# A change to a kernel

A Trainium2 kernel in raw Bass. Each change is traced through the code before it is run; then its result is given, and at the end why.

## The inputs

From the reference program:

~~~python
kernel_name = 'mk_cond_resid_d4_seqx_r8_5b4a4c'
~~~

The reference program's inputs, by name, type and shape:

~~~text
x: float32 [8, 128, 512]
itok_B_0_15: int32 [8]
itok_B_0_7: int32 [8]
itok_B_0_4: int32 [8]
itok_B_2_6: int32 [8]
L0_cond_weight: float32 [16, 512, 512]
L1_cond_W: float32 [512, 512]
L1_cond_Wr: float32 [8, 512]
L1_cond_A: float32 [8, 16, 512]
L1_cond_B: float32 [8, 512, 16]
L2_cond_weight: float32 [512, 512]
L2_cond_bias: float32 [512]
L2_cond_lora_A: float32 [5, 512, 32]
L2_cond_lora_B: float32 [512, 32]
L3_cond_W_gate: float32 [1376, 512]
L3_cond_W_up: float32 [1376, 512]
L3_cond_W_down: float32 [512, 1376]
L3_cond_A_gate: float32 [1, 16, 16, 512]
L3_cond_B_gate: float32 [1, 16, 1376, 16]
L3_cond_A_up: float32 [1, 16, 16, 512]
L3_cond_B_up: float32 [1, 16, 1376, 16]
L3_cond_A_down: float32 [1, 16, 16, 1376]
L3_cond_B_down: float32 [1, 16, 512, 16]
~~~

## The kernel

This version passes the check below. Parts that the changes do not touch are left out, as marked.

~~~python
from contextlib import ExitStack
import concourse.bass as bass
from concourse import mybir
F32 = mybir.dt.float32
F32R = mybir.dt.float32r
I32 = mybir.dt.int32
U32 = mybir.dt.uint32
ALU = mybir.AluOpType
ACT = mybir.ActivationFunctionType
AX_X = mybir.AxisListType.X
P = 128
B, S, D = 8, 128, 512
C = D // P
T = B * S
H = 2
HB = B // H
HT = T // H
# ... lines 18 to 21 left out
RG = 2 * R
FC = 11
LANG_BIAS = 5.0
SCALING1 = 2.0
SCALING = 0.5
BANK = 512
KC = C - 1
# ... lines 29 to 34 stand in the diff
    with ctx:
        base = (nc.sbuf_base + 31) // 32 * 32
        def at(name, off, shape, dt=F32):
            return nc.alloc_sbuf_tensor_at(name, [P, *shape], dt, offset=base + off)
        KB = 1024
        o_xf, o_xb, o_act = 0, 16 * KB, 48 * KB
        o_xa = o_act
# ... lines 42 to 44 left out
        o_wgu = 136 * KB
        o_raw = o_wgu + 16 * KB
        o_slot2 = o_raw + 16 * KB
        o_bst = o_slot2 + 8 * KB
        o_tp = o_bst + 8 * KB
        o_ad = o_tp + 8 * KB
        o_misc = o_ad + 11 * KB
        x_f = at("x_f", o_xf, [B, C, S])
        xa = at("xa", o_xa, [2, C, T], F32R)
        xb = at("xb", o_xb, [2, C, T], F32R)
# ... lines 55 to 69 left out
        a2_hl = at("a2_hl", o_ad, [B, C, 2, R2], F32R)
        b2_raw = at("b2_raw", o_bst + 5 * KB, [D])
        b2_st = at("b2_st", o_slot2, [D], F32R)
        uv = at("uv", o_w0 + 16 * KB, [T], F32R)
# ... lines 74 to 93 stand in the diff
            for k in shape:
                n *= k
            t = at(name, m[0], shape, dt)
# ... lines 97 to 107 stand in the diff
        lo_rows16 = own("lo_rows16", [1])
# ... lines 109 to 114 stand in the diff
        logits = own("logits", [HB, E])
        top_v = own("top_v", [HB, 8])
        top_i = own("top_i", [HB, 8], U32)
# ... lines 118 to 123 left out
        bank = [ctx.enter_context(nc.psum_tensor(f"bank{i}", [P, BANK], F32)) for i in range(8)]
        def sem(name):
            return ctx.enter_context(nc.semaphore(name))
        x_in = [sem(f"x_in{b}") for b in range(B)]
        w0c_in = [sem(f"w0c_in{c}") for c in range(C)]
        w0_in = [[sem(f"w0_in{i}_{k}") for k in range(KC)] for i in range(W0_RING)]
        aw1_in, b1_in, lang_in = sem("aw1_in"), sem("b1_in"), sem("lang_in")
# ... lines 131 to 137 stand in the diff
        out_sent = sem("out_sent")
        const_step, ident_ready, masks_ready, iota_ready = (sem(n) for n in (
            "const_step", "ident_ready", "masks_ready", "iota_ready"))
        t3_zeroed, td_zeroed = sem("t3_zeroed"), sem("td_zeroed")
        td_sel_step, td_banks_zeroed = sem("td_sel_step"), sem("td_banks_zeroed")
        x0_hi, x0_lo, aw1_split = sem("x0_hi"), sem("x0_lo"), sem("aw1_split")
        w0_raw_used, l0_tm, l0_tr = sem("w0_raw_used"), sem("l0_tm"), sem("l0_tr")
        l1_tm, l1_tr = sem("l1_tm"), sem("l1_tr")
# ... lines 146 to 151 stand in the diff
        w12_hi, gap_exp, hg_hi = sem("w12_hi"), sem("gap_exp"), sem("hg_hi")
        x_hi, t2_hi, t3_copied, t3_hi = sem("x_hi"), sem("t2_hi"), sem("t3_copied"), sem("t3_hi")
# ... lines 154 to 160 stand in the diff
            "w12_lo", "router_step", "gap_ready", "h_gated_ready"))
        hg_lo, x_sum, x_lo = sem("hg_lo"), sem("x_sum"), sem("x_lo")
# ... lines 163 to 169 stand in the diff
            return 8 * (l - 1) + C * h + o
        def thin1_bank(h, j):
            return bank[4 + j if h == 0 else j]
# ... lines 173 to 193 left out
        def t3_block(h, g, par):
            rows = slice(64 * par, 64 * par + 64)
# ... lines 196 to 204 stand in the diff
            src = bank[2 + h][rows, 0:2 * S].rearrange("p (q s) -> p q s", s=S)
            return dst[:, :, par], src
        DOWN_PIECES = [(o, slice(h * HT, (h + 1) * HT)) for h in range(H) for o in range(C)][:-1]
        DOWN_PIECES += [(C - 1, slice(first, first + 2 * S)) for first in (T - 4 * S, T - 2 * S)]
# ... lines 209 to 217 stand in the diff
            def ids_of(src, last):
                _, ids = nc.values_load_multi_w_load_instructions(
                    src[0:1, 0:B], engines=[mybir.EngineType.SP], min_val=0, max_val=last,
# ... lines 221 to 244 left out
            for o in range(C):
                sp.dma_start(w1_raw[:, o], w1[:, o]).then_inc(w1_in[o], 16)
            sp.dma_start(b1_raw[:], b1).then_inc(b1_in, 16)
            sp.wait_ge(w0_raw_used, 6)
            sp.wait_ge(w0_lo, KC * 6)
            sp.dma_start(w2_raw[:], w2).then_inc(w2_in, 16)
            for b in range(B):
# ... lines 252 to 286 stand in the diff
            for i, (o, cols) in enumerate(DOWN_PIECES):
                sp.wait_ge(x3_sum, i + 1)
                sp.dma_start(out[o, :, cols].rearrange("p (b s) -> p b s", s=S), x_f_tokens(o, cols)).then_inc(out_sent, 16)
            sp.wait_ge(out_sent, 16 * len(DOWN_PIECES))
        @block.gpsimd
        def _(pool):
# ... lines 293 to 298 left out
            for b in range(1, B):
# ... lines 300 to 303 left out
                pool.tensor_tensor(xa[:, 1, 1:C, cols], x_f[:, b, 1:C],
                                   xa[:, 0, 1:C, cols].bitcast(F32), ALU.subtract).then_inc(x0_lo, 1)
                if b == 2:
                    pool.wait_ge(aw1_in, 16)
                    pool.tensor_copy(aw1_hl[:, :, 0], aw1_raw[:]).then_inc(aw1_split, 1)
                    pool.wait_ge(aw1_split, 1)
                    pool.tensor_tensor(aw1_hl[:, :, 1], aw1_raw[:], aw1_hl[:, :, 0].bitcast(F32),
# ... lines 311 to 316 stand in the diff
            for g in range(2):
                for j in range(HB):
                    rows = slice(32 * j, 32 * j + 32)
                    first = 64 * (j % 2)
# ... lines 321 to 330 stand in the diff
                pool.tensor_copy(td_sel[rows, j // 2, first:first + 64],
                                 sel_raw[rows, 3 * P:3 * P + 64]).then_inc(td_sel_step, 1)
# ... lines 333 to 338 stand in the diff
            def high(dst, src):
                return act.activation(dst, src, ACT.Copy)
            def split_hi(name):
                s, n = split_source[name]
                act.wait_ge(s, n)
                raw, hi, _ = split_views(name)
                high(hi, raw).then_inc(w12_hi, 1)
# ... lines 346 to 398 left out
            def t2_uv_high(h):
                act.wait_ge(l2_tm, h + 1)
                high(uv[0:2 * R2, h * HT:(h + 1) * HT], bank[h][0:2 * R2]).then_inc(t2_uv_hi, 1)
# ... lines 402 to 414 stand in the diff
            t2_high(0)
# ... lines 416 to 424 stand in the diff
                act.wait_ge(l3_tm, h + 1)
                high(t3_sb[:, h], bank[h][:, 0:S]).then_inc(t3_copied, 1)
            def t3_high(h):
                act.wait_ge(t3_done, h + 1)
                act.wait_ge(t3_zeroed, 1)
# ... lines 430 to 447 stand in the diff
            def td_high(h):
                act.wait_ge(td_done, h + 1)
                act.wait_ge(td_zeroed, 1)
                for par in range(2):
# ... lines 452 to 485 stand in the diff
            def low(dst, src, hi):
                return dve.tensor_tensor(dst, src, hi.bitcast(F32), ALU.subtract)
            def split_lo(name):
                raw, hi, lo = split_views(name)
# ... lines 490 to 576 left out
            def x_add(l, h, o):
                n = number(l, h, o)
                dst = x_f_tokens(o, slice(h * HT, (h + 1) * HT))
                dve.wait_ge(main_done, n + 1)
                if l == 1:
                    ins = dve.tensor_tensor(dst, by_batch(bank[4 + n % 4][:]), dst, ALU.add)
                else:
                    ins = dve.scalar_tensor_tensor(out=dst, in0=by_batch(bank[4 + n % 4][:]), scalar=bias_sb[:, o:o + 1],
                                                   in1=dst, op0=ALU.add, op1=ALU.add)
                ins.then_inc(x_sum, 1)
            def x_low(l, h, o):
                cols = slice(h * HT, (h + 1) * HT)
                xs = xa if l == 1 else xb
                dve.wait_ge(x_hi, number(l, h, o) + 1)
                low(by_batch(xs[:, 1, o, cols]), x_f_tokens(o, cols), by_batch(xs[:, 0, o, cols])).then_inc(x_lo, 1)
# ... lines 592 to 599 left out
            def residual(l, h, between):
                for o in range(C + 1):
                    if o < C:
                        x_add(l, h, o)
                    if o > 0:
                        x_low(l, h, o - 1)
                        if between:
                            split_lo(between.pop(0))
# ... lines 608 to 614 left out
            def t2_uv_low(h):
                cols = slice(h * HT, (h + 1) * HT)
                dve.wait_ge(t2_uv_hi, h + 1)
                low(uv[2 * R2:4 * R2, cols], bank[h][0:2 * R2], uv[0:2 * R2, cols]).then_inc(t2_uv_lo, 1)
            def t2_low(h):
                cols = slice(h * HT, (h + 1) * HT)
                dve.wait_ge(masks_ready, 1)
                dve.wait_ge(t2_hi, h + 1)
# ... lines 623 to 645 stand in the diff
                for i, (g, par) in enumerate(T3_BLOCKS):
                    dst, src = t3_block(h, g, par)
                    dve.wait_ge(t3_hi, 4 * h + i + 1)
# ... lines 649 to 674 stand in the diff
                for par in range(2):
                    dst, src = td_block(h, par)
                    dve.scalar_tensor_tensor(out=dst, in0=dst.bitcast(F32), scalar=hi_lo[64 * par:64 * par + 64, 0:1],
                                             in1=src, op0=ALU.mult, op1=ALU.add).then_inc(td_lo, 1)
            def x3_add(i):
                o, cols = DOWN_PIECES[i]
                dst = x_f_tokens(o, cols)
# ... lines 682 to 711 stand in the diff
                act_low(PIECES - C + k)
            for k in range(C, len(DOWN_PIECES)):
                x3_add(k)
        @block.tensor
        def _(pe):
            def transposes(dst, srcs):
                for k, src in enumerate(srcs):
                    ins = pe.transpose(dst[:, k * P:(k + 1) * P], src, ident[:])
# ... lines 720 to 770 left out
            def split_product(dst, w_hi, w_lo, x, h, start, stop, cols=None):
                if cols is None:
                    cols = slice(h * HT, (h + 1) * HT)
                pe.matmul(dst, w_hi, x[0][:, cols], start=start, stop=False)
                pe.matmul(dst, w_hi, x[1][:, cols], start=False, stop=False)
                return pe.matmul(dst, w_lo, x[0][:, cols], start=False, stop=stop)
# ... lines 777 to 845 left out
            def sum_ranks(h):
                pe.wait_ge(t3_copied, h + 1)
                if h == 1:
                    pe.wait_ge(t3_lo, 4)
                for g in range(2):
                    for q in range(2):
# ... lines 852 to 905 stand in the diff
                                        act_f[:, fc, b * S:(b + 1) * S], start=(fc == 0), stop=(fc == FC - 1))
                    if fc == FC - 1:
                        ins.then_inc(td_tm, 1)
            def down_main(i, first, end):
                f, tokens = act_piece(i)
# ... lines 911 to 917 stand in the diff
                o, cols = DOWN_PIECES[i]
                for first in range(cols.start, cols.stop, 2 * S):
                    pair_cols = slice(first, first + 2 * S)
                    dst = down_bank(o, cols)[:, first - cols.start:first - cols.start + 2 * S]
                    ins = pe.matmul(dst, bd_st[:, first // (2 * S), o * P:(o + 1) * P],
                                    td_st[:, pair_cols], start=False, stop=(pair_cols.stop == cols.stop))
                ins.then_inc(down_done, 1)
            def spread_ranks(h):
                pe.wait_ge(td_copied, h + 1)
                for q in range(2):
                    ins = pe.matmul(bank[2 + h][:, q * S:(q + 1) * S], td_sel[:, q], td_sb[:, h], start=True,
                                    stop=True)
                ins.then_inc(td_done, 1)
            pe.wait_ge(ad_in, 16 * B)
# ... lines 932 to 941 stand in the diff
                first, end = (0, C) if h == 0 else (C, len(DOWN_PIECES))
                if f < FC - 1:
                    down_main(i, first, end).then_inc(act_used, 1)
                else:
                    for k in range(first, end):
                        ins = down_main(i, k, k + 1)
# ... lines 948 to 954 stand in the diff
                    pe.wait_ge(td_sel_step, 1 + HB)
                    for half in range(H):
# ... lines 957 to 1015 left out
~~~

## The check

Each version is built for the chip and then run in the instruction-level simulator with its race detector on. The run must end, and the outputs must be finite and agree with the reference within bounds. A version can fail by a data race, a semaphore race, a deadlock, NaN or inf, wrong values, a read of memory that it has not written, or a refusal by the build. The simulator fills memory that was never written with NaN and refuses most reads of bytes that still belong to an earlier tile.

## Change 1, to the kernel above

~~~diff
--- before.py
+++ after.py
@@ -29,6 +29,8 @@
 WARM_UP = 9
 W0_RING = 3
 ACT_RING = 8
+PAIRS = FC // 2
+A11, A12, A22, S1, S2, S3, S4 = range(7)
 def bass_four_residual_layers(nc, xT, ids0, ids1, ids2, ids3, w0, w1, aw1, b1, w2, a2, b2, bias2,
                               wgu, agu, sel, bgu, wd, ad, bd, out):
     ctx = ExitStack()
@@ -74,20 +76,28 @@
         t2_st = at("t2_st", o_w0 + 12 * KB, [T], F32R)
         agu_raw = at("agu_raw", o_w0 + 8 * KB, [B, C, RG])
         t3_sb = at("t3_sb", o_w0, [H, S])
-        t3_sel = at("t3_sel", o_ad + 8 * KB, [2, 2, P])
+        t3_sel = at("t3_sel", o_act + 68 * KB, [2, 2, P])
         t3_st = at("t3_st", o_tp, [2, T], F32R)
-        bgu_raw = [at(f"bgu_raw{i}", o_raw + i * 4 * KB, [B // 2, 2, P]) for i in range(2)]
-        wgu_raw = [at(f"wgu_raw{i}", o_raw + (8 + i * 4) * KB, [C, 2, P]) for i in range(2)]
+        bgu_raw = [at(f"bgu_raw{i}", o_slot2 + (4 - 4 * i) * KB, [B // 2, 2, P]) for i in range(2)]
         bgu_st = [at(f"bgu_st{i}", o_bst + i * 4 * KB, [B // 2, 2, P], F32R) for i in range(2)]
-        wgu_hl = [at(f"wgu_hl{i}", o_wgu + i * 8 * KB, [2, C, 2, P], F32R) for i in range(2)]
-        act_f = at("act_f", o_act, [FC, T])
-        act_hl = [at(f"act_hl{i}", o_xb + i * 4 * KB, [2, HT], F32R) for i in range(ACT_RING)]
+        wgu_hl = at("wgu_hl", o_wgu, [2, C, 2, P], F32R)
+        wgu_raw = [at(f"wgu_raw{i}", o_raw + i * 4 * KB, [C, 2, P]) for i in range(4)]
+        xt = [at(f"xt{i}", o_xa + i * 8 * KB, [2, 2, HT], F32R) for i in range(3)]
+        tx = [at(f"tx{i}", o_act + (52 + 4 * i) * KB, [HB, 2, S]) for i in range(4)]
+        s_tmp = at("s_tmp", o_ad + 6 * KB, [4, 2, P])
+        part = [[at(f"part{g}_{k}", o_act + (72 + 8 * g + 2 * k) * KB, [HT]) for k in range(4)] for g in range(2)]
+        act_f = at("act_f", o_act + 24 * KB, [FC, T])
         ad_raw = at("ad_raw", o_ad, [B, FC, R])
-        td_st = at("td_st", o_slot2 + 4 * KB, [T], F32R)
-        td_sb = at("td_sb", o_wgu, [H, S])
+        td_st = at("td_st", o_act + 68 * KB, [T], F32R)
+        td_sb = at("td_sb", o_wgu + 12 * KB, [H, S])
         td_sel = at("td_sel", o_ad + 10 * KB, [2, P])
-        bd_raw = at("bd_raw", o_raw, [B // 2, D])
+        bd_raw = at("bd_raw", o_tp, [B // 2, D])
         bd_st = at("bd_st", o_bst, [B // 2, D], F32R)
+        wd_raw = at("wd_raw", o_raw, [C, FC, P])
+        wd_hl = at("wd_hl", o_xb, [FC, 2, C, P], F32R)
+        act_hl = [at(f"act_hl{i}", off, [2, HT], F32R) for i, off in enumerate(
+            [o_act + 12 * KB, o_act + 16 * KB, o_act + 20 * KB, o_wgu, o_wgu + 4 * KB, o_wgu + 8 * KB,
+             o_act + 72 * KB, o_act + 76 * KB])]
         m = [o_misc]
         def own(name, shape, dt=F32):
             n = 4
@@ -97,11 +107,7 @@
             m[0] += (n + 31) // 32 * 32
             return t
         ident = own("ident", [P])
-        wd_raw = [own(f"wd_raw{i}", [FC, P]) for i in range(3)]
-        wd_raw += wd_raw[0:1]
-        w1_raw = at("w1_raw", m[0] - 11 * KB, [C, C, P])
-        wd_hl = [at(f"wd_hl{o}", o_act + (44 + 11 * o) * KB, [2, FC, P], F32R) for o in range(C)]
-        sel_raw = at("sel_raw", o_slot2 + 5 * KB, [4 * P + 1])
+        sel_raw = at("sel_raw", o_tp, [4 * P + 1])
         sel_r = own("sel_r", [3, P], F32R)
         hi_lo = own("hi_lo", [1])
         bias_sb = own("bias_sb", [C])
@@ -109,6 +115,8 @@
         lang_i = own("lang_i", [B], I32)
         lang_f = own("lang_f", [B])
         iota_e = own("iota_e", [E])
+        w1_raw = at("w1_raw", m[0], [C, C, P])
+        wc = [at("wc_up", o_wgu, [2, 7, 2, P], F32R), own("wc_gate", [2, 7, 2, P], F32R)]
         assert base + m[0] <= nc.sbuf_usable_end, (base + m[0], nc.sbuf_usable_end)
         m[0] = o_wgu + 15 * KB
         lang_bias = own("lang_bias", [B, E])
@@ -131,7 +139,7 @@
         w1_in = [sem(f"w1_in{o}") for o in range(C)]
         w2_in, a2_in, b2_in, bias_in = sem("w2_in"), sem("a2_in"), sem("b2_in"), sem("bias_in")
         agu_in, sel_in = sem("agu_in"), sem("sel_in")
-        wgu_in = [sem(f"wgu_in{i}") for i in range(2)]
+        wgu_in = [sem(f"wgu_in{i}") for i in range(4)]
         bgu_in = [sem(f"bgu_in{i}") for i in range(2)]
         ad_in, bd_in = sem("ad_in"), sem("bd_in")
         wd_in = [sem(f"wd_in{o}") for o in range(C)]
@@ -146,6 +154,13 @@
         l2_tm, l3_tm, t2_done, t3_done = sem("l2_tm"), sem("l3_tm"), sem("t2_done"), sem("t3_done")
         main_done = sem("main_done")
         gate_done, up_done = sem("gate_done"), sem("up_done")
+        p1_done, p5_done, p6_done, p7_done = sem("p1_done"), sem("p5_done"), sem("p6_done"), sem("p7_done")
+        c11_ready, c12_ready, c21_ready, c22_ready = (sem(n) for n in (
+            "c11_ready", "c12_ready", "c21_ready", "c22_ready"))
+        part_copied, c_added = sem("part_copied"), sem("c_added")
+        xt_formed, xt_hi, xt_lo = sem("xt_formed"), sem("xt_hi"), sem("xt_lo")
+        s_formed, wc_hi, wc_lo = sem("s_formed"), sem("wc_hi"), sem("wc_lo")
+        wd_hi, wd_lo = sem("wd_hi"), sem("wd_lo")
         td_tm, td_done, down_done = sem("td_tm"), sem("td_done"), sem("down_done")
         act_used = sem("act_used")
         w0_hi, y0_copied, x1_hi = sem("w0_hi"), sem("y0_copied"), sem("x1_hi")
@@ -154,7 +169,7 @@
         t3_sel_step = sem("t3_sel_step")
         sel_copied, t2_uv_hi, td_copied = sem("sel_copied"), sem("t2_uv_hi"), sem("td_copied")
         wgu_hi, bgu_hi, silu_done, act_hi = sem("wgu_hi"), sem("bgu_hi"), sem("silu_done"), sem("act_hi")
-        down_hi, td_hi = sem("down_hi"), sem("td_hi")
+        bd_hi, td_hi = sem("bd_hi"), sem("td_hi")
         w0_lo, x1_sum, x1_lo = sem("w0_lo"), sem("x1_sum"), sem("x1_lo")
         ranks_summed = sem("ranks_summed")
         w12_lo, router_step, gap_ready, h_gated_ready = (sem(n) for n in (
@@ -163,7 +178,7 @@
         t2_lo, t3_lo = sem("t2_lo"), sem("t3_lo")
         t2_uv_lo, hi_lo_copied = sem("t2_uv_lo"), sem("hi_lo_copied")
         wgu_lo, bgu_ready, act_mul, act_lo = sem("wgu_lo"), sem("bgu_ready"), sem("act_mul"), sem("act_lo")
-        down_lo, td_lo, x3_sum = sem("down_lo"), sem("td_lo"), sem("x3_sum")
+        bd_ready, td_lo, x3_sum = sem("bd_ready"), sem("td_lo"), sem("x3_sum")
         def w0_landed(b):
             return 16 * (b // W0_RING + (b % W0_RING > 0))
         def number(l, h, o):
@@ -196,9 +211,6 @@
             dst = t3_st[rows, g, h * HT:(h + 1) * HT].rearrange("p (q b s) -> p q b s", b=2, s=S)
             src = bank[2 + g][rows, 0:2 * S].rearrange("p (q s) -> p q s", s=S)
             return dst[:, :, par], src
-        down_splits = {f"wd_{o}": (wd_in[o], 16, wd_raw[o], wd_hl[o]) for o in range(C)}
-        down_splits["bd"] = (bd_in, 16 * B, bd_raw, bd_st)
-        down_nth = {name: i + 1 for i, name in enumerate(down_splits)}
         def td_block(h, par):
             rows = slice(64 * par, 64 * par + 64)
             dst = td_st[rows, h * HT:(h + 1) * HT].rearrange("p (q b s) -> p q b s", b=2, s=S)
@@ -209,9 +221,33 @@
         def down_bank(o, cols):
             last = o == C - 1 and cols.start == T - 2 * S
             return bank[4 if last else (4 + o if cols.start < HT else o)][:, cols.start % HT:(cols.stop - 1) % HT + 1]
+        def chunks_of(n):
+            return 2 * (n // 2) + 1, 2 * (n // 2) + 2
+        def raw_slot(fc):
+            return 0 if fc == 0 else (fc - 1) % 4 ^ 2
+        def raw_uses(fc):
+            return [raw_slot(k) for k in range(fc + 1)].count(raw_slot(fc))
+        def bgu_count(n, i):
+            return 1 + 2 * n + i + 1
+        def c_place(k):
+            return k // 2, k % 2
+        def wc_views(n, part_of):
+            f1, f2 = chunks_of(n)
+            g, w = n % 2, wc[1 - n % 2]
+            if part_of == 0:
+                src, rows = wgu_raw[raw_slot(f1)][:, :, g].rearrange("p (k c) m -> p k c m", k=2), slice(A11, A12 + 1)
+            elif part_of == 1:
+                src, rows = s_tmp[:], slice(S1, S4 + 1)
+            else:
+                src, rows = wgu_raw[raw_slot(f2)][:, 2:C, g].unsqueeze(1), slice(A22, A22 + 1)
+            return src, w[:, 0, rows], w[:, 1, rows]
+        def xt_views(k):
+            hl = [xb[:, i, 0:2, HT:T] if k == 3 else xt[k][:, i] for i in range(2)]
+            return [v.rearrange("p c (b s) -> p b c s", s=S) for v in hl]
         def act_piece(i):
             return i % FC, slice(i // FC * HT, (i // FC + 1) * HT)
         PIECES = H * FC
+        C_PART = (0, 2, 3, 1)
         block = ctx.enter_context(nc.Block())
         @block.sync
         def _(sp):
@@ -252,35 +288,45 @@
                 sp.dma_start(a2_raw[:, b], a2[adapter2[b]]).then_inc(a2_in, 16)
             sp.dma_start(b2_raw[:], b2).then_inc(b2_in, 16)
             sp.dma_start(bias_sb[:], bias2).then_inc(bias_in, 16)
+            sp.wait_ge(l0_tm, 8)
+            sp.wait_ge(l0_tr, 8)
             sp.dma_start(sel_raw[:], sel).then_inc(sel_in, 16)
-            sp.wait_ge(l0_tm, 8)
             for b in range(B):
                 sp.dma_start(agu_raw[:, b], agu[adapter3[b]]).then_inc(agu_in, 16)
-            def load_gate_up(fc, slot):
-                sp.dma_start(wgu_raw[slot][:], wgu[fc]).then_inc(wgu_in[slot], 16)
+            def load_wgu(fc):
+                sp.dma_start(wgu_raw[raw_slot(fc)][:], wgu[fc]).then_inc(wgu_in[raw_slot(fc)], 16)
+            def load_bgu(fc):
                 for b in range(B):
                     rows = slice(64 * (b % 2), 64 * (b % 2) + 64)
-                    sp.dma_start(bgu_raw[slot][rows, b // 2], bgu[adapter3[b], fc]).then_inc(bgu_in[slot], 16)
+                    sp.dma_start(bgu_raw[fc % 2][rows, b // 2], bgu[adapter3[b], fc]).then_inc(bgu_in[fc % 2], 16)
             sp.wait_ge(w12_lo, nth["w2_3"])
-            load_gate_up(0, 0)
-            load_gate_up(1, 1)
+            load_wgu(0)
+            load_bgu(0)
+            load_wgu(1)
+            load_wgu(2)
             sp.wait_ge(l2_tm, 2)
             for b in range(B):
                 sp.dma_start(ad_raw[:, b], ad[adapter3[b]]).then_inc(ad_in, 16)
-            with sp.Fori(0, 4) as i:
-                for u in range(2):
-                    fc = 2 * i + 2 + u
-                    sp.wait_ge(wgu_lo, 2 * i + 1 + u)
-                    sp.wait_ge(bgu_ready, 2 * i + 1 + u)
-                    load_gate_up(fc, u)
-            sp.wait_ge(wgu_lo, FC - 2)
-            sp.wait_ge(bgu_ready, FC - 2)
-            load_gate_up(FC - 1, 0)
-            for o in range(3):
-                sp.dma_start(wd_raw[o][:], wd[o]).then_inc(wd_in[o], 16)
-            sp.wait_ge(down_lo, down_nth["wd_0"])
-            sp.dma_start(wd_raw[3][:], wd[3]).then_inc(wd_in[3], 16)
-            sp.wait_ge(bgu_ready, FC)
+            sp.wait_ge(wgu_lo, 1)
+            sp.wait_ge(bgu_ready, 1)
+            load_bgu(2)
+            sp.wait_ge(main_done, 16)
+            load_bgu(1)
+            load_wgu(3)
+            load_wgu(4)
+            for p in range(1, PAIRS):
+                sp.wait_ge(bgu_ready, bgu_count(2 * p - 1, 1))
+                load_bgu(2 * p + 1)
+                load_bgu(2 * p + 2)
+                if p + 1 < PAIRS:
+                    sp.wait_ge(wc_lo, 3 * 2 * p)
+                    load_wgu(2 * p + 3)
+                    load_wgu(2 * p + 4)
+            sp.wait_ge(bgu_ready, bgu_count(2 * PAIRS - 1, 1))
+            sp.wait_ge(wc_lo, 3 * 2 * PAIRS)
+            for o in range(C):
+                sp.dma_start(wd_raw[:, o], wd[o]).then_inc(wd_in[o], 16)
+            sp.wait_ge(c22_ready, 2 * PAIRS)
             for b in range(B):
                 rows = slice(64 * (b % 2), 64 * (b % 2) + 64)
                 sp.dma_start(bd_raw[rows, b // 2], bd[adapter3[b]]).then_inc(bd_in, 16)
@@ -311,6 +357,7 @@
                                        ALU.subtract).then_inc(aw1_split, 1)
             pool.wait_ge(l0_tr, B)
             pool.wait_ge(w12_lo, nth["a2"])
+            pool.wait_ge(main_done, 8)
             pool.memset(t3_sel[:], 0.0).then_inc(t3_sel_step, 1)
             pool.wait_ge(t3_sel_step, 1)
             pool.wait_ge(sel_in, 16)
@@ -321,10 +368,8 @@
                     pool.tensor_copy(t3_sel[rows, g, j // 2, first:first + 64],
                                      sel_raw[rows, g * P:g * P + 64]).then_inc(t3_sel_step, 1)
                 pool.wait_ge(t3_sel_step, 1 + HB * (g + 1))
-            pool.memset(t3_st[:].bitcast(F32), 0.0).then_inc(t3_zeroed, 1)
             pool.memset(td_sel[:], 0.0).then_inc(td_sel_step, 1)
             pool.wait_ge(td_sel_step, 1)
-            pool.wait_ge(sel_in, 16)
             for j in range(HB):
                 rows = slice(32 * j, 32 * j + 32)
                 first = 64 * (j % 2)
@@ -333,6 +378,8 @@
             pool.wait_ge(td_sel_step, 1 + HB)
             pool.wait_ge(sel_copied, 1)
             pool.wait_ge(hi_lo_copied, 1)
+            pool.memset(t3_st[:].bitcast(F32), 0.0).then_inc(t3_zeroed, 1)
+            pool.wait_ge(t3_done, H)
             pool.memset(td_st[:].bitcast(F32), 0.0).then_inc(td_zeroed, 1)
         @block.scalar
         def _(act):
@@ -402,13 +449,38 @@
             def t2_high(h):
                 act.wait_ge(t2_done, h + 1)
                 high(t2_st[:, h * HT:(h + 1) * HT], bank[2 + h][:]).then_inc(t2_hi, 1)
-            def gate_up_hi(fc, slot, uses, free):
-                act.wait_ge(wgu_in[slot], 16 * uses)
-                if free is not None:
-                    act.wait_ge(up_done, free)
-                high(wgu_hl[slot][:, 0], wgu_raw[slot][:]).then_inc(wgu_hi, 1)
-                act.wait_ge(bgu_in[slot], 16 * B * uses)
-                high(bgu_st[slot][:], bgu_raw[slot][:]).then_inc(bgu_hi, 1)
+            def odd_hi():
+                act.wait_ge(wgu_in[raw_slot(0)], 16)
+                high(wgu_hl[:, 0], wgu_raw[raw_slot(0)][:]).then_inc(wgu_hi, 1)
+                act.wait_ge(bgu_in[0], 16 * B)
+                high(bgu_st[0][:], bgu_raw[0][:]).then_inc(bgu_hi, 1)
+            def wc_high(n, part_of):
+                src, hi, _ = wc_views(n, part_of)
+                if part_of == 0:
+                    if n == 1:
+                        act.wait_ge(up_done, H)
+                    if n >= 2:
+                        act.wait_ge(c21_ready, n - 1)
+                    for fc in chunks_of(n):
+                        act.wait_ge(wgu_in[raw_slot(fc)], 16 * raw_uses(fc))
+                elif part_of == 1:
+                    act.wait_ge(s_formed, 4 * (n + 1))
+                high(hi, src).then_inc(wc_hi, 1)
+            def bgu_high(n, i):
+                fc = chunks_of(n)[i]
+                act.wait_ge(bgu_in[fc % 2], 16 * B * (fc // 2 + 1))
+                if n >= 2:
+                    act.wait_ge(c22_ready, n - 1)
+                else:
+                    act.wait_ge(up_done, H)
+                high(bgu_st[fc % 2][:, :, n % 2], bgu_raw[fc % 2][:, :, n % 2]).then_inc(bgu_hi, 1)
+            def xt_high(k):
+                act.wait_ge(xt_formed, k + 1)
+                if k == 3:
+                    act.wait_ge(up_done, H)
+                else:
+                    act.wait_ge(main_done, 16)
+                high(xt_views(k)[0], tx[k][:]).then_inc(xt_hi, 1)
             t2_uv_high(0)
             act.wait_ge(sel_in, 16)
             high(sel_r[:], sel_raw[:, 0:3 * P].rearrange("p (g m) -> p g m", g=3)).then_inc(sel_copied, 1)
@@ -416,9 +488,10 @@
             for o in range(C):
                 x_high(2, 0, o)
             t2_uv_high(1)
-            gate_up_hi(0, 0, 1, None)
+            odd_hi()
             t2_high(1)
-            gate_up_hi(1, 1, 1, None)
+            for part_of in range(3):
+                wc_high(0, part_of)
             for o in range(C):
                 x_high(2, 1, o)
             def t3_copy(h):
@@ -430,18 +503,32 @@
                 for g, par in T3_BLOCKS:
                     dst, src = t3_block(h, g, par)
                     high(dst, src).then_inc(t3_hi, 1)
-            def silu(fc, h):
-                act.wait_ge(gate_done, 2 * fc + h + 1)
-                act.activation(act_f[:, fc, h * HT:(h + 1) * HT], bank[4 + 2 * h][:], ACT.Silu).then_inc(silu_done, 1)
+            def odd_silu(h):
+                act.wait_ge(gate_done, h + 1)
+                act.activation(act_f[:, 0, h * HT:(h + 1) * HT], bank[4 + 2 * h][:], ACT.Silu).then_inc(silu_done, 1)
+            def copy_part(n, k):
+                done, b = ((p1_done, 0), (p5_done, 2), (p6_done, 0), (p7_done, 0))[k]
+                act.wait_ge(done, n + 1)
+                if n == 0:
+                    act.wait_ge(xt_lo, 2)
+                if n >= 2:
+                    act.wait_ge(silu_done if n % 2 == 0 else act_mul, H + 4 * (n // 2))
+                high(part[n % 2][k][:], bank[4 * (n % 2) + b][:]).then_inc(part_copied, 1)
+            def silu(p, k):
+                i, h = c_place(k)
+                fc = chunks_of(2 * p)[i]
+                act.wait_ge(c_added, 8 * p + k + 1)
+                act.activation(act_f[:, fc, h * HT:(h + 1) * HT], part[0][C_PART[k]][:], ACT.Silu).then_inc(silu_done, 1)
             def act_high(i):
                 f, cols = act_piece(i)
                 if i >= ACT_RING:
                     act.wait_ge(act_used, i - ACT_RING + 1)
                 high(act_hl[i % ACT_RING][:, 0], act_f[:, f, cols]).then_inc(act_hi, 1)
-            def down_split_hi(name):
-                s, n, raw, hl = down_splits[name]
-                act.wait_ge(s, n)
-                high(hl[:] if name == "bd" else hl[:, 0], raw[:]).then_inc(down_hi, 1)
+            def wd_high(f):
+                if f == 0:
+                    for o in range(C):
+                        act.wait_ge(wd_in[o], 16)
+                high(wd_hl[:, f, 0], wd_raw[:, :, f]).then_inc(wd_hi, 1)
             def td_copy(h):
                 act.wait_ge(td_tm, h + 1)
                 high(td_sb[:, h], bank[h][:, 0:S]).then_inc(td_copied, 1)
@@ -452,34 +539,56 @@
                     dst, src = td_block(h, par)
                     high(dst, src).then_inc(td_hi, 1)
             t3_copy(0)
+            for k in range(2):
+                xt_high(k)
             t3_high(0)
             t3_copy(1)
-            silu(0, 0)
+            xt_high(2)
+            odd_silu(0)
             t3_high(1)
-            silu(0, 1)
-            with act.Fori(0, 4) as i:
-                for u in range(2):
-                    fc = 2 * i + 1 + u
-                    gate_up_hi(fc + 1, u, i + 2 if u == 0 else i + 2, 4 * i + 2 + 2 * u)
-                    for h in range(H):
-                        silu(fc, h)
-            gate_up_hi(FC - 1, 0, 6, 2 * (FC - 2))
-            for fc in (FC - 2, FC - 1):
-                for h in range(H):
-                    down_split_hi(f"wd_{2 * (fc - FC + 2) + h}")
-                    silu(fc, h)
-            act.wait_ge(up_done, 2 * FC)
-            act.wait_ge(act_mul, 2 * FC)
-            for i in range(6):
+            odd_silu(1)
+            for i in range(2):
+                bgu_high(0, i)
+            xt_high(3)
+            for n in range(2 * PAIRS):
+                p, g = divmod(n, 2)
+                more = n + 1 < 2 * PAIRS
+                if g == 1:
+                    for k in (2, 3):
+                        silu(p, k)
+                if more:
+                    wc_high(n + 1, 0)
+                copy_part(n, 0)
+                if more:
+                    wc_high(n + 1, 1)
+                copy_part(n, 1)
+                if more:
+                    wc_high(n + 1, 2)
+                copy_part(n, 2)
+                if more:
+                    for i in range(2):
+                        bgu_high(n + 1, i)
+                if g == 0:
+                    for k in (0, 1):
+                        silu(p, k)
+                copy_part(n, 3)
+            act.wait_ge(c22_ready, 2 * PAIRS)
+            for i in range(5):
+                wd_high(i)
+                if i == 0:
+                    act.wait_ge(act_mul, 2 * FC)
                 act_high(i)
-            down_split_hi("bd")
             for h in range(H):
                 td_copy(h)
-            for i in range(6, ACT_RING):
+            for i in range(5, FC):
+                wd_high(i)
                 act_high(i)
-            for h in range(H):
-                td_high(h)
-            for i in range(ACT_RING, PIECES):
+                if i == 7:
+                    for h in range(H):
+                        td_high(h)
+            act.wait_ge(bd_in, 16 * B)
+            high(bd_st[:], bd_raw[:]).then_inc(bd_hi, 1)
+            for i in range(FC, PIECES):
                 act_high(i)
         @block.vector
         def _(dve):
@@ -623,23 +732,87 @@
                 dve.scalar_tensor_tensor(out=t2_st[:, cols], in0=t2_st[:, cols].bitcast(F32),
                                          scalar=lo_rows16[:, 0:1], in1=bank[2 + h][:], op0=ALU.mult,
                                          op1=ALU.add).then_inc(t2_lo, 1)
-            def gate_up_lo(fc, slot, n):
-                dve.wait_ge(wgu_hi, n)
-                low(wgu_hl[slot][:, 1], wgu_raw[slot][:], wgu_hl[slot][:, 0]).then_inc(wgu_lo, 1)
-                dve.wait_ge(bgu_hi, n)
-                dve.scalar_tensor_tensor(out=bgu_st[slot][:], in0=bgu_st[slot][:].bitcast(F32),
-                                         scalar=lo_rows16[:, 0:1], in1=bgu_raw[slot][:],
-                                         op0=ALU.mult, op1=ALU.add).then_inc(bgu_ready, 1)
+            def low_rows(st, raw):
+                return dve.scalar_tensor_tensor(out=st, in0=st.bitcast(F32), scalar=lo_rows16[:, 0:1], in1=raw,
+                                                op0=ALU.mult, op1=ALU.add)
+            def odd_lo():
+                dve.wait_ge(wgu_hi, 1)
+                low(wgu_hl[:, 1], wgu_raw[raw_slot(0)][:], wgu_hl[:, 0]).then_inc(wgu_lo, 1)
+                dve.wait_ge(bgu_hi, 1)
+                low_rows(bgu_st[0][:], bgu_raw[0][:]).then_inc(bgu_ready, 1)
+            def form_s(n, k):
+                f1, f2 = chunks_of(n)
+                raw1, raw2 = wgu_raw[raw_slot(f1)], wgu_raw[raw_slot(f2)]
+                a = {"11": raw1[:, 0:2, n % 2], "12": raw1[:, 2:C, n % 2],
+                     "21": raw2[:, 0:2, n % 2], "22": raw2[:, 2:C, n % 2]}
+                if k == 0:
+                    for fc in (f1, f2):
+                        dve.wait_ge(wgu_in[raw_slot(fc)], 16 * raw_uses(fc))
+                    if n == 0:
+                        dve.wait_ge(l2_tm, H)
+                    ins = dve.tensor_tensor(s_tmp[:, 0], a["21"], a["22"], ALU.add)
+                elif k == 1:
+                    dve.wait_ge(s_formed, 4 * n + 1)
+                    ins = dve.tensor_tensor(s_tmp[:, 1], s_tmp[:, 0], a["11"], ALU.subtract)
+                elif k == 2:
+                    ins = dve.tensor_tensor(s_tmp[:, 2], a["11"], a["21"], ALU.subtract)
+                else:
+                    dve.wait_ge(s_formed, 4 * n + 2)
+                    ins = dve.tensor_tensor(s_tmp[:, 3], a["12"], s_tmp[:, 1], ALU.subtract)
+                ins.then_inc(s_formed, 1)
+            def wc_low(n, part_of):
+                src, hi, lo = wc_views(n, part_of)
+                dve.wait_ge(wc_hi, 3 * n + part_of + 1)
+                low(lo, src, hi).then_inc(wc_lo, 1)
+            def bgu_low(n, i):
+                fc = chunks_of(n)[i]
+                dve.wait_ge(bgu_hi, bgu_count(n, i))
+                low_rows(bgu_st[fc % 2][:, :, n % 2], bgu_raw[fc % 2][:, :, n % 2]).then_inc(bgu_ready, 1)
+            def form_t(k):
+                b11, b12, b21, b22 = (x_f[:, h * HB:(h + 1) * HB, 2 * d:2 * d + 2] for d in range(2) for h in range(H))
+                if k == 0:
+                    dve.wait_ge(x_sum, number(2, 1, 1) + 1)
+                    ins = dve.tensor_tensor(tx[0][:], b12, b11, ALU.subtract)
+                elif k == 1:
+                    dve.wait_ge(x_sum, number(2, 1, 3) + 1)
+                    dve.wait_ge(xt_formed, 1)
+                    ins = dve.tensor_tensor(tx[1][:], b22, tx[0][:], ALU.subtract)
+                elif k == 2:
+                    ins = dve.tensor_tensor(tx[2][:], b22, b12, ALU.subtract)
+                else:
+                    dve.wait_ge(xt_formed, 2)
+                    ins = dve.tensor_tensor(tx[3][:], b21, tx[1][:], ALU.subtract)
+                ins.then_inc(xt_formed, 1)
+            def xt_low(k):
+                hi, lo = xt_views(k)
+                dve.wait_ge(xt_hi, k + 1)
+                low(lo, tx[k][:], hi).then_inc(xt_lo, 1)
             t2_uv_low(0)
             dve.wait_ge(sel_in, 16)
             dve.tensor_copy(hi_lo[:], sel_raw[:, 4 * P:4 * P + 1]).then_inc(hi_lo_copied, 1)
             t2_low(0)
             residual(2, 0, [])
             t2_uv_low(1)
-            gate_up_lo(0, 0, 1)
+            odd_lo()
             t2_low(1)
-            gate_up_lo(1, 1, 2)
-            residual(2, 1, [])
+            for k in range(4):
+                form_s(0, k)
+            for part_of in range(3):
+                wc_low(0, part_of)
+            x_add(2, 1, 0)
+            x_add(2, 1, 1)
+            x_low(2, 1, 0)
+            form_t(0)
+            x_low(2, 1, 1)
+            x_add(2, 1, 2)
+            x_low(2, 1, 2)
+            x_add(2, 1, 3)
+            form_t(1)
+            x_low(2, 1, 3)
+            for k in range(2, 4):
+                form_t(k)
+            for k in range(2):
+                xt_low(k)
             def t3_low(h):
                 if h == 0:
                     dve.wait_ge(hi_lo_copied, 1)
@@ -649,26 +822,32 @@
                     dve.scalar_tensor_tensor(out=dst, in0=dst.bitcast(F32),
                                              scalar=hi_lo[64 * par:64 * par + 64, 0:1],
                                              in1=src, op0=ALU.mult, op1=ALU.add).then_inc(t3_lo, 1)
-            def act_product(fc, h):
-                n = 2 * fc + h
-                dve.wait_ge(silu_done, n + 1)
-                dve.wait_ge(up_done, n + 1)
-                dst = act_f[:, fc, h * HT:(h + 1) * HT]
+            def odd_product(h):
+                dve.wait_ge(silu_done, h + 1)
+                dve.wait_ge(up_done, h + 1)
+                dst = act_f[:, 0, h * HT:(h + 1) * HT]
                 dve.tensor_tensor(dst, bank[5 + 2 * h][:], dst, ALU.mult).then_inc(act_mul, 1)
+            def add_c(n, k):
+                ready, b = ((c11_ready, 1), (c12_ready, 2), (c21_ready, 3), (c22_ready, 0))[k]
+                dve.wait_ge(ready, n + 1)
+                dve.wait_ge(part_copied, 4 * n + C_PART[k] + 1)
+                dst = part[n % 2][C_PART[k]]
+                dve.tensor_tensor(dst[:], bank[4 * (n % 2) + b][:], dst[:], ALU.add).then_inc(c_added, 1)
+            def act_product(p, k):
+                i, h = c_place(k)
+                dst = act_f[:, chunks_of(2 * p)[i], h * HT:(h + 1) * HT]
+                dve.wait_ge(silu_done, H + 4 * p + k + 1)
+                dve.wait_ge(c_added, 8 * p + 4 + k + 1)
+                dve.tensor_tensor(dst, part[1][C_PART[k]][:], dst, ALU.mult).then_inc(act_mul, 1)
             def act_low(i):
                 f, cols = act_piece(i)
                 dve.wait_ge(act_hi, i + 1)
                 low(act_hl[i % ACT_RING][:, 1], act_f[:, f, cols], act_hl[i % ACT_RING][:, 0]).then_inc(act_lo, 1)
-            def down_split_lo(name):
-                _, _, raw, hl = down_splits[name]
-                dve.wait_ge(down_hi, down_nth[name])
-                if name == "bd":
-                    dve.scalar_tensor_tensor(out=hl[:], in0=hl[:].bitcast(F32), scalar=lo_rows16[:, 0:1],
-                                             in1=raw[:], op0=ALU.mult, op1=ALU.add).then_inc(down_lo, 1)
-                else:
-                    low(hl[:, 1], raw[:], hl[:, 0]).then_inc(down_lo, 1)
+            def wd_low(f):
+                dve.wait_ge(wd_hi, f + 1)
+                low(wd_hl[:, f, 1], wd_raw[:, :, f], wd_hl[:, f, 0]).then_inc(wd_lo, 1)
             def zero_td_bank(h):
-                dve.wait_ge(t3_copied, h + 1)
+                dve.wait_ge(c_added, 8 * PAIRS - 4)
                 dve.memset(bank[h][:, 0:S], 0.0).then_inc(td_banks_zeroed, 1)
             def td_low(h):
                 dve.wait_ge(td_hi, 2 * h + 2)
@@ -682,30 +861,58 @@
                 dve.wait_ge(down_done, i + 1)
                 dve.tensor_tensor(dst, by_batch(down_bank(o, cols)), dst, ALU.add).then_inc(x3_sum, 1)
             t3_low(0)
-            act_product(0, 0)
+            xt_low(2)
+            odd_product(0)
             t3_low(1)
+            odd_product(1)
+            for i in range(2):
+                bgu_low(0, i)
+            xt_low(3)
+            for n in range(2 * PAIRS):
+                p, g = divmod(n, 2)
+                more = n + 1 < 2 * PAIRS
+                if more:
+                    form_s(n + 1, 0)
+                    form_s(n + 1, 2)
+                if n > 0:
+                    for k in (2, 3):
+                        add_c(n - 1, k)
+                if more:
+                    form_s(n + 1, 1)
+                    wc_low(n + 1, 0)
+                    form_s(n + 1, 3)
+                if n > 0 and g == 0:
+                    for k in (2, 3):
+                        act_product(p - 1, k)
+                add_c(n, 0)
+                if more:
+                    for part_of in (1, 2):
+                        wc_low(n + 1, part_of)
+                if g == 1:
+                    act_product(p, 0)
+                add_c(n, 1)
+                if more:
+                    for i in range(2):
+                        bgu_low(n + 1, i)
+                if g == 1:
+                    act_product(p, 1)
             for h in range(H):
                 zero_td_bank(h)
-            act_product(0, 1)
-            with dve.Fori(0, 4) as i:
-                for u in range(2):
-                    fc = 2 * i + 1 + u
-                    gate_up_lo(fc + 1, u, fc + 2)
+            for k in (2, 3):
+                add_c(2 * PAIRS - 1, k)
+                act_product(PAIRS - 1, k)
+            for i in range(5):
+                wd_low(i)
+                act_low(i)
+            for i in range(5, FC):
+                wd_low(i)
+                act_low(i)
+                if i == 8:
                     for h in range(H):
-                        act_product(fc, h)
-            gate_up_lo(FC - 1, 0, FC)
-            for fc in (FC - 2, FC - 1):
-                for h in range(H):
-                    down_split_lo(f"wd_{2 * (fc - FC + 2) + h}")
-                    act_product(fc, h)
-            for i in range(6):
-                act_low(i)
-            down_split_lo("bd")
-            for i in range(6, ACT_RING):
-                act_low(i)
-            for h in range(H):
-                td_low(h)
-            for i in range(ACT_RING, PIECES - C):
+                        td_low(h)
+            dve.wait_ge(bd_hi, 1)
+            low_rows(bd_st[:], bd_raw[:]).then_inc(bd_ready, 1)
+            for i in range(FC, PIECES - C):
                 act_low(i)
             for k in range(C):
                 x3_add(k)
@@ -852,54 +1059,94 @@
                         ins = pe.matmul(bank[2 + g][:, q * S:(q + 1) * S], t3_sel[:, g, q], t3_sb[:, h], start=True,
                                         stop=True)
                 ins.then_inc(t3_done, 1)
-            def gate_up_main(g, h, slot):
+            def odd_main(g, h):
                 for c in range(C):
-                    hl = wgu_hl[slot]
-                    split_product(bank[4 + 2 * h + g][:], hl[:, 0, c, g], hl[:, 1, c, g],
+                    split_product(bank[4 + 2 * h + g][:], wgu_hl[:, 0, c, g], wgu_hl[:, 1, c, g],
                                   (xb[:, 0, c], xb[:, 1, c]), h, c == 0, False)
-            def gate_up_lora(g, h, slot):
+            def lora3(dst, fc, g, h, shared=True):
                 for q in range(2):
                     pair = 2 * h + q
-                    ins = pe.matmul(bank[4 + 2 * h + g][:, q * 2 * S:(q + 1) * 2 * S], bgu_st[slot][:, pair, g],
-                                    t3_st[:, g, pair * 2 * S:(pair + 1) * 2 * S], start=False, stop=(q == 1))
-                ins.then_inc(up_done if g else gate_done, 1)
+                    ins = pe.matmul(dst[:, q * 2 * S:(q + 1) * 2 * S], bgu_st[fc % 2][:, pair, g],
+                                    t3_st[:, g, pair * 2 * S:(pair + 1) * 2 * S], start=False, stop=(q == 1),
+                                    skip_group_check=shared)
+                return ins
+            def odd_lora(g, h):
+                lora3(bank[4 + 2 * h + g], 0, g, h, shared=False).then_inc(up_done if g else gate_done, 1)
+            def x_block(d, h):
+                cols = slice(h * HT, (h + 1) * HT)
+                return [[xb[:, i, 2 * d + c, cols] for c in range(2)] for i in range(2)]
+            def t_block(k):
+                return [[xt[k][:, i, c] for c in range(2)] for i in range(2)]
+            def product(dst, n, a, x, start, stop):
+                w = wc[1 - n % 2]
+                for c in range(2):
+                    hi, lo = w[:, 0, a, c], w[:, 1, a, c]
+                    pe.matmul(dst[:], hi, x[0][c], start=(start and c == 0), stop=False, skip_group_check=True)
+                    pe.matmul(dst[:], hi, x[1][c], start=False, stop=False, skip_group_check=True)
+                    ins = pe.matmul(dst[:], lo, x[0][c], start=False, stop=(stop and c == 1), skip_group_check=True)
+                return ins
+            def step3(n):
+                p, g = divmod(n, 2)
+                f1, f2 = chunks_of(n)
+                x, w, y, z = (bank[4 * g + k] for k in range(4))
+                pe.wait_ge(wc_lo, 3 * n + 1)
+                if n >= 2:
+                    pe.wait_ge(c_added, 4 * (n - 1))
+                product(x, n, A11, x_block(0, 0), True, True).then_inc(p1_done, 1)
+                product(w, n, A12, x_block(1, 0), True, False)
+                pe.wait_ge(bgu_ready, bgu_count(n, 0))
+                lora3(w, f1, g, 0).then_inc(c11_ready, 1)
+                pe.wait_ge(wc_lo, 3 * n + 2)
+                if n == 0:
+                    pe.wait_ge(xt_lo, 1)
+                product(y, n, S1, t_block(0), True, True).then_inc(p5_done, 1)
+                pe.wait_ge(part_copied, 4 * n + 1)
+                if n == 0:
+                    pe.wait_ge(xt_lo, 2)
+                product(x, n, S2, t_block(1), False, True).then_inc(p6_done, 1)
+                pe.wait_ge(part_copied, 4 * n + 2)
+                product(y, n, S4, x_block(1, 1), False, False)
+                lora3(y, f1, g, 1).then_inc(c12_ready, 1)
+                pe.wait_ge(part_copied, 4 * n + 3)
+                if n == 0:
+                    pe.wait_ge(xt_lo, 3)
+                product(x, n, S3, t_block(2), False, True).then_inc(p7_done, 1)
+                pe.wait_ge(wc_lo, 3 * n + 3)
+                if n == 0:
+                    pe.wait_ge(xt_lo, 4)
+                product(z, n, A22, x_block(0, 1), True, False)
+                pe.wait_ge(bgu_ready, bgu_count(n, 1))
+                lora3(z, f2, g, 0).then_inc(c21_ready, 1)
+                pe.wait_ge(part_copied, 4 * n + 4)
+                lora3(x, f2, g, 1).then_inc(c22_ready, 1)
             pe.wait_ge(agu_in, 16 * B)
             thin3(0)
             pe.wait_ge(t3_sel_step, 1 + 2 * HB)
             pe.wait_ge(x_lo, number(2, 0, C - 1) + 1)
             pe.wait_ge(wgu_lo, 1)
             pe.wait_ge(x_sum, number(2, 0, 0) + 1 + 5)
-            gate_up_main(0, 0, 0)
+            odd_main(0, 0)
             sum_ranks(0)
-            gate_up_main(1, 0, 0)
+            odd_main(1, 0)
             thin3(1)
             pe.wait_ge(bgu_ready, 1)
             pe.wait_ge(t3_lo, 4)
             for g in range(2):
-                gate_up_lora(g, 0, 0)
+                odd_lora(g, 0)
             pe.wait_ge(x_lo, number(2, 1, C - 1) + 1)
-            gate_up_main(0, 1, 0)
+            odd_main(0, 1)
             sum_ranks(1)
-            gate_up_main(1, 1, 0)
+            odd_main(1, 1)
             pe.wait_ge(t3_lo, 8)
             for g in range(2):
-                gate_up_lora(g, 1, 0)
-            with pe.Fori(0, (FC - 1) // 2) as i:
-                for u in range(2):
-                    fc = 2 * i + 1 + u
-                    slot = 1 - u
-                    pe.wait_ge(wgu_lo, fc + 1)
-                    pe.wait_ge(bgu_ready, fc + 1)
-                    for h in range(H):
-                        pe.wait_ge(silu_done, 2 * fc - 1 + h)
-                        gate_up_main(0, h, slot)
-                        gate_up_lora(0, h, slot)
-                        pe.wait_ge(act_mul, 2 * fc - 1 + h)
-                        gate_up_main(1, h, slot)
-                        gate_up_lora(1, h, slot)
+                odd_lora(g, 1)
+            for n in range(2 * PAIRS):
+                if n == 1:
+                    pe.wait_ge(act_mul, H)
+                step3(n)
             def down_ranks(fc):
                 for h in range(H):
-                    pe.wait_ge(act_mul, 2 * fc + h + 1)
+                    pe.wait_ge(act_mul, 2 * fc + h + 1 if fc >= FC - 2 else 2 * (FC - 2))
                     for j in range(HB):
                         b = HB * h + j
                         ins = pe.matmul(bank[h][32 * j:32 * j + R, 0:S], ad_raw[:, b, fc],
@@ -911,7 +1158,7 @@
                 hl = act_hl[i % ACT_RING]
                 for o, cols in DOWN_PIECES[first:end]:
                     here = slice(cols.start - tokens.start, cols.stop - tokens.start)
-                    ins = split_product(down_bank(o, cols), wd_hl[o][:, 0, f], wd_hl[o][:, 1, f],
+                    ins = split_product(down_bank(o, cols), wd_hl[:, f, 0, o], wd_hl[:, f, 1, o],
                                         (hl[:, 0], hl[:, 1]), None, f == 0, False, here)
                 return ins
             def down_lora(i):
@@ -932,10 +1179,11 @@
             pe.wait_ge(td_banks_zeroed, H)
             for fc in range(FC):
                 down_ranks(fc)
-            pe.wait_ge(down_lo, down_nth["wd_3"])
             for i in range(PIECES):
                 h, f = divmod(i, FC)
                 pe.wait_ge(act_lo, i + 1)
+                if h == 0:
+                    pe.wait_ge(wd_lo, f + 1)
                 if i == FC:
                     pe.wait_ge(td_lo, 4)
                     pe.wait_ge(x3_sum, 1)
@@ -948,7 +1196,7 @@
                         if k == end - 1:
                             ins.then_inc(act_used, 1)
                         if k == 0:
-                            pe.wait_ge(down_lo, down_nth["bd"])
+                            pe.wait_ge(bd_ready, 1)
                             pe.wait_ge(td_lo, 2)
                         down_lora(k)
                 if i == 2:
~~~

### Trace

1. Hunks in order.
 - Constants: `PAIRS` = 5 and seven row indices.
 - Layout in KiB from base: `xt` 48-72, `act_f` 72-116, `tx` 100-116, `t3_sel`/`td_st` 116-120, `part` 120-136, `wc_up`/`wgu_hl` from 136, `wgu_raw` 152-168, `wd_raw` 152-174, `bgu_raw` 168-176, `t3_st`/`sel_raw`/`bd_raw` from 184, `s_tmp` 198-202, `td_sel` 202-203, `wd_hl` 16-60, `act_hl` at 60-72, 136-148 and 120-128.
 - Own area: `wd_raw` leaves, `wc_gate` enters, `w1_raw` lies at its start.
 - Semaphores: `p*_done`, `c**_ready`, `part_copied`, `c_added`, `xt_*`, `s_formed`, `wc_*`, `wd_*`, `bd_*`.
 - Helpers for slots, counts and views.
 - SP loads by pair. Pool moves the zeroings of `t3_st` and `td_st`.
 - ACT, DVE and PE replace the ten-chunk loop by ten `step3` calls, two per pair. The down projection reads `wd_hl`.

2. Space: three `wd_raw` slots of 5632 B (16896 B) leave and 14336 B enter, so the asserted end falls. `w1_raw` is 8192 B, inside the 14336 B of `wc_gate`.

3. Is the algebra right? `form_s` gives S1 = A21+A22, S2 = S1-A11, S3 = A11-A21, S4 = A12-S2. `form_t` gives T1 = B12-B11, T2 = B22-T1, T3 = B22-B12 and B21-T2. Bank w holds A12·B21 and adds part 0 (A11·B11): C11. Bank y holds S1T1+S4B22 and adds part 2 (A11B11+S2T2): C12. Bank z holds A22·(B21-T2) and adds part 3 (which includes S3T3): C21. Bank x adds part 1 (S1T1): C22. `x_block(0, 1)` reads the `xb` bytes that `xt_views(3)` replaced, guarded by `xt_lo` 4. The algebra closes.

4. PSUM. Each step uses four different banks. Bank x starts once and later products have `start=False`, so by the Trainium skill's page on PSUM the written bits remain and they accumulate. Before each addition PE waits `part_copied` 4n+1, 4n+3, 4n+4, and bank y waits 4n+2. Reuse at n = 2 waits `c_added` 4, at n = 9 32, which are exactly the four adds of step n-2. Step 0 follows `t3_lo` 8; step 1 follows `act_mul` 2. These close.

5. Raw weight slots: chunks 0, 1, 2, 3, 4, 5, 6 go to 0, 2, 3, 0, 1, 2, 3. Slot 0 is reloaded after `wgu_lo` 1; slots 2 and 3 after `wc_lo` 6 at p = 1. The last reload, p = 3, waits for 18 and brings chunks 9 and 10. `raw_uses` gives 1 for chunk 1 and 2 for chunk 5. `bgu_count(1, 1)` is 5, the total once steps 0 and 1 are lowered; the last is 21 = 1 + 20. `wd_raw` comes after 21 and `wc_lo` 30. No reload is early.

6. Weight rows: `wc_high(n, 0)` for n = 2 waits `c21_ready` 1, after every product of step 0. n = 1 waits `up_done` 2, since `wc_up` covers `wgu_hl`. `s_tmp` is rewritten by DVE only after `wc_low(n, 1)`, which waited for ACT's read through `wc_hi`.

7. Inside `form_s`, do the same-engine reads wait for their writes? `k == 1` reads row 0 after `dve.wait_ge(s_formed, 4 * n + 1)`. `k == 3` reads row 1 through `a["12"], s_tmp[:, 1]` after `dve.wait_ge(s_formed, 4 * n + 2)`. In the prologue the order is 0, 1, 2, 3, so for n = 0 the value 2 is row 1's increment. This one closes.

8. In the loop the order differs: `form_s(n + 1, 0)`, `form_s(n + 1, 2)`, the adds, `form_s(n + 1, 1)`, `wc_low(n + 1, 0)`, `form_s(n + 1, 3)`. For step 1, `s_formed` stands at 4; k = 0 makes it 5, k = 2 makes it 6, k = 1 makes it 7. k = 3 waits for 4·1+2 = 6, which k = 2 met. Row 1's writer is the increment to 7, and nothing waits for it.

9. Does the intervening `wc_low(n + 1, 0)` order it? Its wait is `wc_hi` 3(n+1)+1, raised by `wc_high(n + 1, 0)`, which waits only for raw loads and `up_done` or `c21_ready`. None follows k = 1. The Trainium skill's VectorE page says the drain does not make a same-engine read after write safe. It also reports that a semaphore or one intervening DVE op removed the staleness on the chip. The value would therefore probably be right, but no semaphore orders the pair. The other DVE chains carry an exact wait: `xt_formed` 1 and 2, `c_added` before each product. The same gap recurs for steps 1 to 9; step 5 would need 23 and waits for 22.

10. Adds and silu: `c_added` order is k = 0, 1, 2, 3 per step. `silu(p, k)` waits 8p+k+1 and `act_product` 8p+5+k, both exact. `part[0]` is rewritten at n = 2 after `silu_done` 6, `part[1]` at n = 3 after `act_mul` 6. Both hold.

11. Deadlock at the entry? PE needs `t3_lo` 4. DVE first needs `xt_hi` 2, ACT needs `xt_formed` 2 and `l3_tm` 1, and these need only `main_done` 16 and `thin3(0)`. In the loop, ACT's silus 0 and 1 precede `copy_part(n, 3)`, but `c12_ready` needs only two copies and its add three. No cycle appears.

12. Down path: `zero_td_bank` waits `c_added` 36, which covers banks 0 and 1 of step 8. `down_ranks` waits 18 for old chunks, then 19 to 22. `wd_hl` ends at 60 where `act_hl[0]` starts, and ACT first waits `c22_ready` 10. `bd_raw` replaces `t3_st` after the same count. `bd_ready` comes after `act_low(10)`, and PE needs it only in piece 10. `td_st` is zeroed after `t3_done` 2. These close.

13. `sel_raw` at 184 is read by Pool, ACT and DVE before the `t3_st` memset, which waits `sel_copied` and `hi_lo_copied`. Some earlier tenants of 184 and of `o_w0` lie in left-out lines.

14. Weighing: layout, algebra, banks and progress hold in the printed lines. What remains is DVE's read of `s_tmp[:, 1]`, whose wait fits the prologue order and is one short in the loop order. It is the same on every schedule. The forecast is a data race on `s_tmp`; the remaining doubt is whether the race detector takes the intervening DVE instruction as ordering.

Verdict before the run: it fails with a data race (chance of passing: 40 in 100).

### Result

The version failed with a data race.

~~~text
RaceCondition: Single-core race (core 0)
READ(s_tmp_98) without proper synchronization with prior op WRITE(s_tmp_98) which is DVE instruction #176, but this READ is only synchronized with DVE instructions through #175.
Prior Instruction I-1966 : DVE TensorTensor wait:S[s_formed]>=5 out=[dt.float32@s_tmp_98_set+256:[[1024, 128], [1, 256]]] in=[dt.float32@s_tmp_98_set:[[1024, 128], [1, 256]], dt.float32@wgu_raw2_89_set+128:[[1024, 128], [256, 2], [1, 128]]] op=AluOpType.subtract  update:S[s_formed]++1
Current Instruction I-1970 : DVE TensorTensor wait:S[s_formed]>=6 out=[dt.float32@s_tmp_98_set+768:[[1024, 128], [1, 256]]] in=[dt.float32@wgu_raw2_89_set+640:[[1024, 128], [256, 2], [1, 128]], dt.float32@s_tmp_98_set+256:[[1024, 128], [1, 256]]] op=AluOpType.subtract  update:S[s_formed]++1
~~~

## Trying a fix

Step 9 found this fault. The message's first number, 5, is the k == 1 write's wait at n = 1; 6 is the k == 3 read's. Row 1 brings `s_formed` to 7. Waiting for `4 * n + 3` covers row 1 in both orders.

~~~diff
--- before.py
+++ after.py
@@ -758,5 +758,5 @@
                     ins = dve.tensor_tensor(s_tmp[:, 2], a["11"], a["21"], ALU.subtract)
                 else:
-                    dve.wait_ge(s_formed, 4 * n + 2)
+                    dve.wait_ge(s_formed, 4 * n + 3)
                     ins = dve.tensor_tensor(s_tmp[:, 3], a["12"], s_tmp[:, 1], ALU.subtract)
                 ins.then_inc(s_formed, 1)
~~~

Before k == 3 the other three rows are always issued, in the order 0, 1, 2 or 0, 2, 1, so `4 * n + 3` counts the write of row 1 and can always be reached. No space or other count changes, and the wait lies on DVE's own earlier work, so no deadlock arises. The remaining risk is a later fault that this early stop hid, in the step loop, the down projection or the left-out tenants of the moved buffers. Chance of passing: 77 in 100.

The patched version failed with a data race.

~~~text
RaceCondition: Single-core race (core 0)
WRITE(s_tmp_98) without proper synchronization with prior op READ(s_tmp_98) which is DVE instruction #180, but this WRITE is only synchronized with DVE instructions through #178.
Prior Instruction I-1975 : DVE TensorTensor wait:S[wc_hi]>=5 out=[dt.float32r@wc_up_134_set+2560:[[3584, 128], [1, 1024]]] in=[dt.float32@s_tmp_98_set:[[1024, 128], [1, 1024]], dt.float32@wc_up_134_set+768:[[3584, 128], [1, 1024]]] op=AluOpType.subtract  update:S[wc_lo]++1
Current Instruction I-1987 : DVE TensorTensor wait:S[wgu_in1]>=16 out=[dt.float32@s_tmp_98_set:[[1024, 128], [1, 256]]] in=[dt.float32@wgu_raw1_88_set:[[1024, 128], [256, 2], [1, 128]], dt.float32@wgu_raw1_88_set+512:[[1024, 128], [256, 2], [1, 128]]] op=AluOpType.add  update:S[s_formed]++1
~~~

### A second try, on top of the first

The first fault is gone; another that it hid now shows. The prior op, waiting for `wc_hi` 5, is `wc_low(1, 1)`: it reads all four rows of `s_tmp` and raises `wc_lo` to 3·1+1+1 = 5. The current op is `form_s(2, 0)`, which overwrites row 0. It waits for `wgu_in1` 16, a load, and so stays synchronized only through DVE #178, while the read is #180. Step 6 took DVE's program order as enough; `wc_hi` orders ACT's read, not DVE's own. The change set this off by reusing one `s_tmp` for every step. A repair can make k == 0 of step n wait for `wc_low(n - 1, 1)`, whose count is 3(n-1)+2 = 3n-1. Rows 1 to 3 follow that wait on the same engine, so one place serves all rows and all steps from 1 to 9.

~~~diff
--- before.py
+++ after.py
@@ -751,4 +751,6 @@
                     if n == 0:
                         dve.wait_ge(l2_tm, H)
+                    else:
+                        dve.wait_ge(wc_lo, 3 * n - 1)
                     ins = dve.tensor_tensor(s_tmp[:, 0], a["21"], a["22"], ALU.add)
                 elif k == 1:
~~~

`wc_low(n - 1, 1)` always stands earlier in DVE's order than `form_s(n, 0)`, so the count 3n-1 is reachable and adds no cycle. It also implies ACT's read, through `wc_hi`. Other in-place chains on DVE, in `part`, `bgu_st`, `act_f` and `td_st`, pass through another engine or carry an exact count. The remaining risk is a fault in later steps or in the down projection, which the run has not yet reached. Chance of passing: 83 in 100.

The patched version passed the check.

The run confirms both waits together: the check finds no race and the values agree. The patched version was not run on a chip. The `s_formed` wait names the missing write, and the `wc_lo` wait orders the reuse of row 0, so the patch cures what the race detector reported. For the second pair no fault on a chip was shown: it is a read followed by a write on one in-order engine, with four DVE instructions between them in the reported case. A second `s_tmp`, alternated by step, would be another repair if 4 KiB were free for it; it was not run.

## Why change 1 failed

The deciding rule, from both messages, is that DVE's program order synchronizes neither a DVE read with an earlier DVE write nor a DVE write with an earlier DVE read; a wait or an explicit drain has to prove the earlier instruction complete, the wait by counting its increment or one that is ordered after it. Before the change these lines did not exist: the ten-chunk loop split raw weights directly and had no `s_tmp`.

For the first pair, the Trainium skill's VectorE page agrees that the drain is no fence, but it reports that one intervening DVE op removed the staleness. `wc_low(n + 1, 0)` is such an op, so a chip would likely read right; this was not run.

The trace in hindsight. Steps 8 and 9 decided the first fault, and they hold. The first result settles the doubt that step 14 left: the race detector does not take an intervening DVE instruction as ordering. Step 6 rested the reuse of `s_tmp` on DVE's issue order after `wc_low(n, 1)`. The first try's run, which corrected only the count, showed that this is not enough for the detector. Step 14 named the read of `s_tmp[:, 1]` as all that remained, and so missed this overwrite too. Step 13 left some earlier tenants to left-out lines. The patched version keeps the rest of the design, which supports the closures of steps 3 to 5 and 10 to 12.

To carry over. When calls that share one counting semaphore are issued in one order in a prologue and another in a loop, recount for each order which increment a same-engine reader's wait proves; then ask the same of each overwrite of a reused buffer.
